# A change to a kernel

A Trainium2 kernel in raw Bass. Each change is traced through the code before it is run; then its result is given, and at the end why.

## The inputs

From the reference program:

~~~python
kernel_name = 'mk_vit_tower_d2_tok_img1024_r4_640e9c'
~~~

The reference program's inputs, by name, type and shape:

~~~text
x: float32 [64, 3, 128, 128]
L0_tok_W1: float32 [768, 256]
L0_tok_b1: float32 [256]
L0_tok_W2: float32 [256, 256]
L0_tok_b2: float32 [256]
L0_attn_Wq: float32 [256, 1024]
L0_attn_Wk: float32 [256, 1024]
L0_attn_Wv: float32 [256, 1024]
L0_attn_Wo: float32 [1024, 256]
L0_ffn_sh_gate: float32 [256, 128]
L0_ffn_sh_up: float32 [256, 128]
L0_ffn_sh_down: float32 [128, 256]
L0_ffn_r_gate: float32 [7, 256, 128]
L0_ffn_r_up: float32 [7, 256, 128]
L0_ffn_r_down: float32 [7, 128, 256]
L0_ffn_w_r: float32 [256, 7]
L0_ffn_b_r: float32 [7]
L0_ffn_routing_bias: float32 [7]
L1_attn_wq: float32 [256, 64]
L1_attn_bq: float32 [64]
L1_attn_wqc: float32 [64, 128]
L1_attn_bqc: float32 [128]
L1_attn_wqr: float32 [256, 128]
L1_attn_bqr: float32 [128]
L1_attn_wkv: float32 [256, 64]
L1_attn_bkv: float32 [64]
L1_attn_wkr: float32 [256, 128]
L1_attn_bkr: float32 [128]
L1_attn_wkc: float32 [64, 128]
L1_attn_bkc: float32 [128]
L1_attn_wv: float32 [64, 256]
L1_attn_bv: float32 [256]
L1_attn_wo: float32 [256, 256]
L1_attn_bo: float32 [256]
L1_ffn_router_weight: float32 [16, 256]
L1_ffn_router_bias: float32 [16]
L1_ffn_w_gate: float32 [16, 128, 256]
L1_ffn_w_up: float32 [16, 128, 256]
L1_ffn_w_down: float32 [16, 256, 128]
~~~

## The kernel

This version passes the check below. Parts that the changes do not touch are left out, as marked.

~~~python
import math
from contextlib import ExitStack
import numpy as np
import concourse.bass as bass
from concourse import mybir
F32 = mybir.dt.float32
F32R = mybir.dt.float32r
BF16 = mybir.dt.bfloat16
ALU = mybir.AluOpType
ACT = mybir.ActivationFunctionType
AX = mybir.AxisListType
P = 128
D = 256
KD = D // P
IMAGES = 64
SEQ = 64
TOKENS = IMAGES * SEQ
TILE = 512
TILES = TOKENS // TILE
BLOCKS = TOKENS // P
CH = TILE // P
IMG_T = TILE // SEQ
PATCH = 3 * 16 * 16
KP = PATCH // P
EPS = 1e-5
NEG = -1e30
HEADS = 16
PAIRS = HEADS // 2
DK0 = 64
DK1 = D // HEADS
QKV0 = HEADS * DK0
HB0 = QKV0 // P
INNER = 128
WCOLS = 2 * D + D
AT_DOWN = 2 * D
RING = 3
def most_blocks(tokens, top_k, experts):
    full = (tokens * top_k - experts) // P + experts
    return full + full % 2
CHUNKS0 = ((0, 12), (12, 24), (24, 32))
CHUNKS1 = ((0, 8), (8, 20), (20, 28), (28, 32))
MOVES0 = (("scatter", 0), ("scatter", 1), ("scatter", 2), ("weights", 0), ("gather", 0), ("gather", 1), ("gather", 2))
MOVES1 = (("scatter", 0), ("scatter", 1), ("scatter", 2), ("gather", 0), ("scatter", 3), ("gather", 1), ("gather", 2), ("gather", 3))
E0, E1 = 8, 16
SPLIT_EXPERTS = E1
GROUPS = 4
DVE_BN = 6
def is_first(i):
    return isinstance(i, int) and i == 0
def at_least(eng, sem, value):
    if not isinstance(value, int) or value > 0:
        eng.wait_ge(sem, value)
def hold(eng, sem, value):
    eng.wait_ge(sem, value)
    eng.nop(nofuse=True)
def looped(eng, n, body):
    body(0)
    with eng.Fori(1, n - 1) as i:
        body(i)
    body(n - 1, last=True)
def row_statistics(dve, core, st, stats, step, block, count):
    for c in range(count):
        last = dve.bn_stats(st[:, c, :], core.h[:, bass.ds(block + c, 1), :].rearrange("p a n -> p (a n)"))
    last.then_inc(stats, 1)
    hold(dve, stats, 3 * step + 1)
    for c in range(count):
        last = dve.bn_aggr(st[:, c, 0:2], st[:, c, :])
    last.then_inc(stats, 1)
    dve.wait_ge(stats, 3 * step + 2)
    dve.tensor_scalar(core.mv[:, bass.ds(block, count), :], st[:, :, 0:2], 1.0, None, ALU.mult).then_inc(stats, 1)
def product3(eng, out, lhs, rhs, start=True, stop=True):
    terms = ((0, 0), (0, 1), (1, 0))
    for n, (a, b) in enumerate(terms):
        mm = eng.matmul(out, lhs[a], rhs[b], start=start and n == 0, stop=stop and n == len(terms) - 1)
    return mm
class Core:
    def __init__(self, nc, ctx, dram):
        self.nc, self.ctx, self.dram = nc, ctx, dram
        self.early, self.spent = None, []
        sb = self.sb
        self.h = sb(ctx, "h", [P, BLOCKS, D])
        self.mv = sb(ctx, "mv", [P, BLOCKS, 2])
        self.var_eps, self.rstd = sb(ctx, "var_eps", [P, BLOCKS]), sb(ctx, "rstd", [P, BLOCKS])
        self.xn0 = sb(ctx, "xn0", [P, CH, D])
        self.ident = sb(ctx, "ident", [P, P])
        self.ident_bf = sb(ctx, "ident_bf", [P, P], BF16)
        self.mask = sb(ctx, "mask", [P, SEQ])
        self.mask_bf = sb(ctx, "mask_bf", [P, TILE], BF16)
        self.steps = sb(ctx, "steps", [P, P])
        self.before_bf = sb(ctx, "before_bf", [P, P], BF16)
        self.ones_bf = sb(ctx, "ones_bf", [P, P], BF16)
        widths = (E0, E1)
        self.wr = [[sb(ctx, f"wr_{part}{i}", [P, KD, n], F32R) for part in ("hi", "lo")] for i, n in enumerate(widths)]
        self.bias = [[sb(ctx, f"router_bias{i}{j}", [P, n]) for j in range(2)] for i, n in enumerate(widths)]
        self.norm = Norm(self)
    def sb(self, ctx, name, shape, dt=F32):
        return ctx.enter_context(self.nc.sbuf_tensor(name, shape, dt))
    def ps(self, ctx, name, shape):
        return ctx.enter_context(self.nc.psum_tensor(name, shape, F32))
    def sem(self, name):
        if self.early is None:
            return self.ctx.enter_context(self.nc.semaphore(name))
        self.spent.append(self.early.enter_context(self.nc.semaphore(name)))
        return self.spent[-1]
    def clear_spent(self, pool):
        numbers = sorted(handle.num for handle in self.spent)
        assert numbers == list(range(numbers[0], numbers[-1] + 1))
        pool.sem_clear(range(numbers[0], numbers[-1] + 1))
def patch_phase(core, stages, w_qk):
    nc, d = core.nc, core.dram
    with ExitStack() as ctx:
        sb = lambda name, shape, dt=F32: core.sb(ctx, "pa_" + name, shape, dt)
        sem = lambda name: core.sem("pa_" + name)
        w1_in, w2_in = sb("w1_in", [P, KP, D]), sb("w2_in", [P, KD, D])
        w1 = [sb("w1_hi", [P, KP, D], F32R), sb("w1_lo", [P, KP, D], F32R)]
        w2 = [sb("w2_hi", [P, KD, D], F32R), sb("w2_lo", [P, KD, D], F32R)]
        b1, b2, earlier = sb("b1", [P, KD]), sb("b2", [P, D]), sb("earlier", [P, P])
        x = [sb(f"x{i}", [P, KP, TILE]) for i in range(2)]
        xs = [[sb(f"x_hi{i}", [P, KP, TILE], F32R), sb(f"x_lo{i}", [P, KP, TILE], F32R)] for i in range(2)]
        act = sb("act", [P, KD, TILE])
        acts = [sb("act_hi", [P, KD, TILE], F32R), sb("act_lo", [P, KD, TILE], F32R)]
        st = sb("st", [P, CH, DVE_BN])
        p_hid = [core.ps(ctx, f"pa_hid{i}", [P, KD, TILE]) for i in range(2)]
        p_out = [core.ps(ctx, f"pa_out{i}", [P, CH, D]) for i in range(2)]
        w_in, c_in = sem("w_in"), sem("c_in")
        x_in = [sem("x_in0"), sem("x_in1")]
# ... lines 127 to 134 left out
        def _(sp):
            for k in range(KP):
                sp.dma_start(w1_in[:, k, :], d["W1"][:, k, :]).then_inc(first_in[k], 16)
                sp.dma_start(x[0][:, k, :], d["x"][0][:, k, :]).then_inc(first_in[k], 16)
            sp.dma_start(w2_in[:], d["W2"]).then_inc(w_in, 16)
            sp.dma_start(x[1][:], d["x"][1]).then_inc(x_in[1], 16)
            def load(u, t):
                sp.wait_ge(x_lo, t - 2)
                sp.dma_start(x[u][:], d["x"][bass.ds(t, 1)].rearrange("a p k n -> (a p) k n")).then_inc(x_in[u], 16)
            sp.wait_ge(first_lo, KP)
            sp.dma_start(x[0][:], d["x"][2]).then_inc(x_in[0], 16)
            with sp.Fori(1, TILES // 2 - 1) as t2:
                load(1, 2 * t2 + 1)
                load(0, 2 * t2 + 2)
            load(1, TILES - 1)
        @block.gpsimd
        def _(pool):
# ... lines 152 to 154 left out
        def _(act_e):
# ... lines 156 to 188 left out
        def _(dve):
# ... lines 190 to 228 left out
        def _(pe):
# ... lines 230 to 328 left out
def experts_phase(core, layer, experts, width, top_k, out=None, next_w=None):
    nc, d = core.nc, core.dram
    name = f"e{layer}_"
    with ExitStack() as ctx:
# ... lines 333 to 390 left out
        def _(sp):
            w_d = d[f"we{layer}"]
            for e in range(2):
                sp.dma_start(w_in[e][:], w_d[e]).then_inc(w_here[e], 16)
            with sp.Fori(1, experts // 2) as e2:
                for par in range(2):
                    sp.wait_ge(w_split, 2 * (2 * e2 + par - 1))
                    sp.dma_start(w_in[par][:], w_d[bass.ds(2 * e2 + par, 1)].rearrange("a p n -> (a p) n"))\
                        .then_inc(w_here[par], 16)
            if out is not None:
                for t in range(TILES):
                    sp.wait_ge(added, (experts - 1) * TILES + t + 2)
                    rows = slice(CH * t, CH * (t + 1))
                    sp.dma_start(out[:, rows, :], core.h[:, rows, :]).then_inc(stored, 16)
                sp.wait_ge(stored, 16 * TILES)
        @block.gpsimd
        def _(pool):
# ... lines 408 to 440 left out
        def _(act):
# ... lines 442 to 474 left out
        def _(dve):
# ... lines 476 to 613 left out
        def _(pe):
# ... lines 615 to 679 left out
class Pairs:
    def __init__(self, chunks, rooms, ahead, shared):
        own = lambda c: [("own", c, j) for j in range((chunks[c][1] - chunks[c][0]) // 2)]
        self.order = [pair for c in range(ahead) for pair in own(c)]
        for c in range(len(chunks)):
            late = own(c + ahead) if c + ahead < len(chunks) else []
            for j in range(rooms[c] // 2):
                self.order += [("sorted", c, j)] + late[j:j + 1]
        self.is_own = [kind == "own" for kind, _, _ in self.order]
        self.has_hidden = [shared or not own for own in self.is_own]
        self.owns = [sum(self.is_own[:i]) for i in range(len(self.order))]
        self.moves = [i - owns for i, owns in enumerate(self.owns)]
        self.hiddens = [sum(self.has_hidden[:i]) for i in range(len(self.order))]
        self.of_hidden = [i for i, has in enumerate(self.has_hidden) if has]
        self.of_move = [i for i, own in enumerate(self.is_own) if not own]
        self.first_move = self.of_move[0]
        self.moves_in = [sum(self.order[i][1] <= c for i in self.of_move) for c in range(len(chunks))]
        self.last_own = [max(i for i, pair in enumerate(self.order) if pair[:2] == ("own", c)) for c in range(len(chunks))]
    def steps(self, stage, step):
        i = step - stage
        return [i] if 0 <= i < len(self.order) else []
def routed_phase(core, layer, experts, width, top_k, chunks, ahead, moves, combine_step, out=None, next_w=None):
    nc, d = core.nc, core.dram
    name = f"e{layer}_"
    shared = layer == 0
    real = experts - 1 if shared else experts
    counts = [high - low for low, high in chunks]
    rooms = [most_blocks(count * P, top_k, real) for count in counts]
    count, room = max(counts), max(rooms)
    plan = Pairs(chunks, rooms, ahead, shared)
    total = len(plan.order) + 3
    at_w = 0
    groups = [(c, first) for c, (low, high) in enumerate(chunks) for first in range(low, high, 2)]
    LOADS, STORES = 4, 2
    with ExitStack() as ctx:
        sb = lambda n, shape, dt=F32: core.sb(ctx, name + n, shape, dt)
        sem = lambda n: core.sem(name + n)
        w = [sb("w_hi", [P, experts * WCOLS], F32R), sb("w_lo", [P, experts * WCOLS], F32R)]
        xn = sb("xn", [P, BLOCKS - CH, D])
        wr, bias = core.wr[layer], core.bias[layer]
        moved = [sb(f"moved{i}", [P, 2, D]) for i in range(LOADS)]
        xt = [[sb(f"xt_{part}{i}", [P, KD * 2 * P], F32R) for i in range(2)] for part in ("hi", "lo")]
        gated = [sb(f"gated{i}", [P, 2, INNER]) for i in range(2)]
        hid = [[sb(f"hid_{part}{i}", [P, 2 * P], F32R) for i in range(2)] for part in ("hi", "lo")]
        y = [sb(f"y{i}", [P, 2, D]) for i in range(STORES)]
        yg = [xn[:, 2 * top_k * i:2 * top_k * (i + 1), :] for i in range(RING)]
        comb_, scores_, vals_, above_, equal_, rank_, sel_, restart_ = (
            sb(n, [P, count, width]) for n in ("comb", "scores", "vals", "above", "equal", "rank", "sel", "restart"))
        restart_e_ = {n: sb(f"restart_e{n}", [P, width, n]) for n in sorted(set(counts))}
        inc_, slot_ = sb("inc", [P, width * count]), rank_[:].rearrange("p b e -> p (b e)")
        sel_bf_ = sb("sel_bf", [P, width * count], BF16)
        top_, tally_ = sb("top", [P, count, 8]), sb("tally", [P, count])
        nblk, cum, base, ones = (sb(n, [P, width]) for n in ("nblk", "cum", "base", "ones"))
        starts = sb("starts", [P, count])
        big = sb("big", [P, max(count * top_k * width, room * width)])
        weight = sb("weight", [P, BLOCKS, top_k])
        nth = sb("nth", [P, top_k])
        row_of = sb("row_of", [P, BLOCKS, top_k], mybir.dt.int32)
        expert_f = sb("expert_f", [1, room])
        expert_at = sb("expert_at", [1, len(chunks), room], mybir.dt.int32)
        if layer == 1:
            pick_ = [sb(f"pick{i}", [P, count, GROUPS]) for i in range(4)]
            wins = sb("wins", [P, BLOCKS, GROUPS])
        st = sb("st", [P, CH, DVE_BN])
        p_xt, p_gu, p_y = ([core.ps(ctx, name + f"p_{n}{i}", [P, TILE]) for i in range(2)] for n in ("xt", "gu", "y"))
        p_ht, p_small = core.ps(ctx, name + "p_ht", [P, TILE]), core.ps(ctx, name + "p_small", [P, TILE])
        p_lg = p_small[:, 0:2 * width]
        p_rank_, p_tot_ = (p_small[:, at:at + width * count] for at in (2 * width, 2 * width + width * count))
        norm = core.norm
        consts, w_first, w_here = sem("consts"), sem("w_first"), sem("w_here")
        xn_done, turned, xt_hi, xt_lo, projected = (sem(n) for n in ("xn_done", "turned", "xt_hi_done", "xt_lo_done", "projected"))
        logits, biased, sig, route, sel_ready, ranked, routed, known = (
            sem(n) for n in ("logits", "biased", "sig", "route", "sel_ready", "ranked", "routed", "known"))
        silu, valued, hid_turned, hid_hi, hid_lo, down, y_out, y_added = (
            sem(n) for n in ("silu", "valued", "hid_turned", "hid_hi_done", "hid_lo_done", "down", "y_out", "y_added"))
        scattered = [sem(f"scattered{c}") for c in range(len(chunks))]
        loaded = [sem(f"loaded{i}") for i in range(LOADS)]
        y_stored = [sem(f"y_stored{i}") for i in range(STORES)]
        gathered = [sem(f"gathered{i}") for i in range(RING)]
        rounds, combined, stored = sem("rounds"), sem("combined"), sem("stored")
        if next_w is not None:
            next_here, next_split, stats = [sem("next_here0"), sem("next_here1")], sem("next_split"), sem("stats")
        def own_rows(n):
            return core.xn0[:, n, :] if n < CH else xn[:, n - CH, :]
        def own_block(i):
            _, c, j = plan.order[i]
            return chunks[c][0] + 2 * j
        block = ctx.enter_context(nc.Block())
        @block.sync
        def _(sp):
            for first in range(experts - 1, -1, -1) if shared else range(0, experts, 4):
                few = 1 if shared else 4
                for part in range(2):
                    sp.dma_start(w[part][:, first * WCOLS:(first + few) * WCOLS].bitcast(F32).rearrange("p (a n) -> p a n", n=WCOLS),
                                 d["we_parts"][part, at_w + first:at_w + first + few].rearrange("a p n -> p a n"))\
                        .then_inc(w_first if shared and first == real else w_here, 16)
            def load(x):
                _, c, j = plan.order[plan.of_move[x]]
                if j == 0:
                    sp.wait_ge(scattered[c], 16 * counts[c] * top_k)
                if x >= LOADS:
                    sp.wait_ge(turned, plan.of_move[x - LOADS] + 1)
                sp.dma_start(moved[x % LOADS][:], d["rows"][c][2 * P * j:2 * P * (j + 1)].rearrange("(b p) n -> p b n", p=P))\
                    .then_inc(loaded[x % LOADS], 16)
            def store(x):
                _, c, j = plan.order[plan.of_move[x]]
                sp.wait_ge(y_out, x + 1)
                sp.dma_start(d["results"][c][2 * P * j:2 * P * (j + 1)].rearrange("(b p) n -> p b n", p=P), y[x % STORES][:])\
                    .then_inc(y_stored[x % STORES], 16)
            for x in range(-LOADS, len(plan.of_move) + 3):
                if 0 <= x + LOADS < len(plan.of_move):
                    load(x + LOADS)
                if 0 <= x - 3 < len(plan.of_move):
                    store(x - 3)
            if out is not None:
                for g, (_, first) in enumerate(groups):
                    sp.wait_ge(combined, g + 1)
                    sp.dma_start(out[:, first:first + 2, :], core.h[:, first:first + 2, :]).then_inc(stored, 16)
                sp.wait_ge(stored, 16 * len(groups))
        @block.gpsimd
        def _(pool):
            pool.memset(restart_[:], 1.0)
            for part in restart_e_.values():
                pool.memset(part[:], 1.0)
            pool.memset(ones[:], 1.0)
            if layer == 1:
                for g in range(GROUPS):
                    pool.memset(wins[:, :, g:g + 1], float(g))
            pool.memset(vals_[:], -1.0).then_inc(consts, 1)
            pool.wait_ge(consts, 1)
            pool.memset(restart_[:, :, 0:1], 0.0)
            for part in restart_e_.values():
                last = pool.memset(part[:, :, 0:1], 0.0)
            last.then_inc(consts, 1)
            if layer == 0:
                core.clear_spent(pool)
            def scatter(c):
                pool.wait_ge(routed, c + 1)
                for n in range(*chunks[c]):
                    for k in range(top_k):
                        pool.indirect_dma_start(out=d["rows"][c][0:rooms[c] * P],
                                                out_offset=bass.IndirectOffsetOnAxis(ap=row_of[:, n, k:k + 1], axis=0),
                                                in_=own_rows(n), in_offset=None, bounds_check=rooms[c] * P - 1,
                                                oob_is_err=False).then_inc(scattered[c], 16)
            def gather(c):
                if c == 0:
                    for sent in range(sum(high <= CH + 2 * top_k * RING or low < CH + 2 * top_k * RING for low, high in chunks)):
                        pool.wait_ge(scattered[sent], 16 * counts[sent] * top_k)
                for i in range(STORES):
                    pool.wait_ge(y_stored[i], 16 * sum(x % STORES == i for x in range(plan.moves_in[c])))
                for g, (of, first) in enumerate(groups):
                    if of != c:
                        continue
                    if g >= RING:
                        pool.wait_ge(combined, g - RING + 1)
                    for n in range(2):
                        for k in range(top_k):
                            pool.indirect_dma_start(out=yg[g % RING][:, n * top_k + k, :], out_offset=None,
                                                    in_=d["results"][c][0:rooms[c] * P],
                                                    in_offset=bass.IndirectOffsetOnAxis(ap=row_of[:, first + n, k:k + 1], axis=0),
                                                    bounds_check=rooms[c] * P - 1, oob_is_err=False).then_inc(gathered[g % RING], 16)
            for move, c in moves:
                if move == "scatter":
                    scatter(c)
                elif move == "gather":
                    gather(c)
                else:
                    split_pieces(pool, *next_w, d["wa1"], 4, next_here, next_split)
        @block.scalar
        def _(act):
            def turned_high(i):
                act.wait_ge(turned, i + 1)
                if i >= 2:
                    act.wait_ge(projected, i - 1)
                act.copy(xt[0][i % 2][:], p_xt[i % 2][:]).then_inc(xt_hi, 1)
            def gate(i):
                h = plan.hiddens[i]
                act.wait_ge(projected, i + 1)
                if h >= 2:
                    act.wait_ge(hid_turned, h - 1)
                act.activation(gated[h % 2][:], p_gu[h % 2][:].rearrange("p (b n) -> p b n", n=2 * INNER)[:, :, 0:INNER], ACT.Silu)\
                   .then_inc(silu, 1)
            def hidden_high(i):
                h = plan.hiddens[i]
                act.wait_ge(hid_turned, h + 1)
                if h >= 2:
                    act.wait_ge(down, h - 1)
                act.copy(hid[0][h % 2][:], p_ht[:, 0:2 * P]).then_inc(hid_hi, 1)
            def result(i):
                h, x = plan.hiddens[i], plan.moves[i]
                act.wait_ge(down, h + 1)
                if x >= STORES:
                    act.wait_ge(y_stored[x % STORES], 16 * (x // STORES))
                act.copy(y[x % STORES][:].rearrange("p b n -> p (b n)"), p_y[h % 2][:]).then_inc(y_out, 1)
            for s in range(total):
                for i in plan.steps(0, s):
                    turned_high(i)
                for i in plan.steps(1, s):
                    if plan.has_hidden[i]:
                        gate(i)
                for i in plan.steps(2, s):
                    if plan.has_hidden[i]:
                        hidden_high(i)
                for i in plan.steps(3, s):
                    if not plan.is_own[i]:
                        result(i)
                if s == 2:
                    norm.root(act, norm.LATE)
                for c in range(len(chunks)):
                    if s == plan.last_own[c] + 1:
                        if shared:
                            act.wait_ge(biased, c + 1)
                        else:
                            act.wait_ge(logits, plan.owns[plan.last_own[c]] + 1)
                        act.activation(scores_[:, 0:counts[c]], comb_[:, 0:counts[c]], ACT.Sigmoid).then_inc(sig, 1)
            if next_w is not None:
                norm.root(act, norm.EARLY)
        @block.vector
        def _(dve):
            then = Chain(dve, route)
            flat = lambda a: a.rearrange("p b e -> p (b e)")
            def normalise_pair(i):
                n = own_block(i)
                for m in (n, n + 1):
                    last = dve.tensor_scalar(own_rows(m), core.h[:, m, :], core.mv[:, m, 0:1], core.rstd[:, m:m + 1],
                                             ALU.subtract, ALU.mult)
                last.then_inc(xn_done, 1)
            def turned_low(i):
                dve.wait_ge(xt_hi, i + 1)
                dve.tensor_tensor(xt[1][i % 2][:], p_xt[i % 2][:], xt[0][i % 2][:].bitcast(F32), ALU.subtract).then_inc(xt_lo, 1)
            def take_logits(i):
                at = 2 * plan.order[i][2]
                dve.wait_ge(projected, i + 1)
                dve.tensor_tensor(comb_[:, at:at + 2, :], p_lg.rearrange("p (b e) -> p b e", e=width),
                                  bias[0][:].rearrange("p (b e) -> p b e", b=1).broadcast_to([P, 2, width]), ALU.add).then_inc(logits, 1)
            def hidden_values(i):
                h = plan.hiddens[i]
                dve.wait_ge(silu, h + 1)
                up = p_gu[h % 2][:].rearrange("p (b n) -> p b n", n=2 * INNER)[:, :, INNER:2 * INNER]
                dve.tensor_tensor(gated[h % 2][:], gated[h % 2][:], up, ALU.mult).then_inc(valued, 1)
            def hidden_low(i):
                h = plan.hiddens[i]
                dve.wait_ge(hid_hi, h + 1)
                dve.tensor_tensor(hid[1][h % 2][:], p_ht[:, 0:2 * P], hid[0][h % 2][:].bitcast(F32), ALU.subtract).then_inc(hid_lo, 1)
            def add_shared(i):
                n, h = own_block(i), plan.hiddens[i]
                dve.wait_ge(down, h + 1)
                rows = core.h[:, n:n + 2, :]
                dve.tensor_tensor(rows, rows, p_y[h % 2][:].rearrange("p (b n) -> p b n", n=D), ALU.add).then_inc(y_added, 1)
            def rows_of(c):
                return (part[:, 0:counts[c]] for part in (comb_, scores_, vals_, above_, equal_, rank_, sel_, restart_))
            def choose_groups(c):
                comb, scores, vals, *_ = rows_of(c)
                count = counts[c]
                pick = [part[:, 0:count] for part in pick_]
                dve.wait_ge(sig, c + 1)
                by_group = vals.rearrange("p b (g m) -> p b g m", g=GROUPS)
                member = lambda i: by_group[:, :, :, i]
                won = wins[:, chunks[c][0]:chunks[c][1], :]
                then(dve.tensor_tensor(vals, scores, bias[1][:].rearrange("p (c n) -> p c n", c=1).broadcast_to([P, count, width]), ALU.add))
                dve.tensor_tensor(pick[0], member(0), member(1), ALU.max)
                dve.tensor_tensor(pick[1], member(0), member(1), ALU.min)
                dve.tensor_tensor(pick[2], member(2), member(3), ALU.max)
                then(dve.tensor_tensor(pick[3], member(2), member(3), ALU.min))
                then(dve.tensor_tensor(pick[1], pick[1], pick[3], ALU.max))
                then(dve.tensor_tensor(pick[3], pick[0], pick[2], ALU.min))
                then(dve.tensor_tensor(pick[1], pick[1], pick[3], ALU.max))
                then(dve.tensor_tensor(pick[0], pick[0], pick[2], ALU.max))
                then(dve.tensor_tensor(pick[0], pick[0], pick[1], ALU.add))
                pairs = [(slice(0, GROUPS - far), slice(far, GROUPS), pick[far]) for far in range(1, GROUPS)]
                for low, high, beats in pairs:
                    last = dve.tensor_tensor(beats[:, :, low], pick[0][:, :, low], pick[0][:, :, high], ALU.is_ge)
                then(last)
                for low, high, beats in pairs:
                    then(dve.tensor_tensor(won[:, :, low], won[:, :, low], beats[:, :, low], ALU.add))
                    then(dve.tensor_tensor(won[:, :, high], won[:, :, high], beats[:, :, low], ALU.subtract))
                kept, outside = pick[1], pick[2]
# ... lines 957 to 1015 left out
            def weigh_experts(c):
                comb, scores, _, _, _, rank, sel, restart = rows_of(c)
# ... lines 1018 to 1099 left out
        def _(pe):
            columns = {}
            def find_expert(i, b):
                _, c, j = plan.order[i]
# ... lines 1104 to 1106 left out
            def turn_pair(i):
# ... lines 1108 to 1111 left out
                else:
                    x = plan.moves[i]
                    pe.wait_ge(loaded[x % LOADS], 16 * (x // LOADS + 1))
                    rows = [moved[x % LOADS][:, b, :] for b in range(2)]
# ... lines 1116 to 1121 left out
            def project(i):
                pe.wait_ge(xt_lo, i + 1)
                of_block = lambda k, b: [part[i % 2][:, (2 * k + b) * P:(2 * k + b + 1) * P] for part in xt]
                if plan.is_own[i]:
# ... lines 1126 to 1128 left out
                    if plan.order[i][1] > 0:
                        pe.wait_ge(routed, plan.order[i][1])
# ... lines 1131 to 1156 left out
            def down_product(i, finding):
                h = plan.hiddens[i]
                pe.wait_ge(hid_lo, h + 1)
                if h >= 2:
# ... lines 1161 to 1163 left out
                    else:
                        pe.wait_ge(y_out, plan.moves[j] + 1)
# ... lines 1166 to 1196 left out
class Banks:
    def __init__(self, full, free, order, base=(0, 0), absent=()):
        self.full, self.free, self.order, self.base, self.absent = full, free, order, base, absent
    def before(self, t, place):
        bank = self.order[place]
        same = lambda places: sum(self.order[n] == bank for n in places)
        if is_first(t):
            return self.base[bank] + same(n for n in range(place) if n not in self.absent)
        return t * same(range(len(self.order))) + self.base[bank] + same(range(place)) - same(self.absent)
    def wait_free(self, eng, t, place):
        at_least(eng, self.free[self.order[place]], self.before(t, place))
    def wait_full(self, eng, t, place):
        eng.wait_ge(self.full[self.order[place]], self.before(t, place) + 1)
    def wait_read(self, eng, t, place):
        eng.wait_ge(self.free[self.order[place]], self.before(t, place) + 1)
# ... lines 1212 to 1232 left out
def attention0_phase(core, w_in, w_qk):
    nc, d = core.nc, core.dram
    nb = HB0
    with ExitStack() as ctx:
# ... lines 1237 to 1266 left out
        def tail_before(c):
            bank = j.order[W[c]]
            return j.before(TILES, j.order.index(bank)) + sum(j.order[place] == bank for place in W[:c])
# ... lines 1270 to 1274 left out
        def _(sp):
            sp.wait_ge(e_free, 1)
            for e in range(SPLIT_EXPERTS):
                if e > 0:
                    sp.wait_ge(e_split, 2 * e)
                sp.dma_start(e_in, d["we"][e]).then_inc(e_here, 16)
                for part, have in ((0, e_hi), (1, e_lo[:])):
                    sp.wait_ge(e_split, 2 * e + 1 + part)
                    sp.dma_start(d["we_parts"][part, e], have.bitcast(F32)).then_inc(e_stored, 16)
                for c, first in blank[e * len(blank) // SPLIT_EXPERTS:(e + 1) * len(blank) // SPLIT_EXPERTS]:
                    sp.dma_start(d["rows"][c][first * P:(first + 8) * P].rearrange("(b p) n -> p b n", p=P),
                                 zero[:].rearrange("p (b n) -> p b n", b=1).broadcast_to([P, 8, D])).then_inc(filled, 16)
            sp.wait_ge(e_stored, 32 * SPLIT_EXPERTS)
            sp.wait_ge(filled, 16 * len(blank))
        @block.gpsimd
        def _(pool):
# ... lines 1291 to 1320 left out
        def _(act):
# ... lines 1322 to 1325 left out
            def projected(t, place, out):
                j.wait_full(act, t, place)
                bank = j.order[place]
# ... lines 1329 to 1364 left out
        def _(dve):
# ... lines 1366 to 1386 left out
            def add(t, c, tail=False):
                bank = j.order[W[c]]
# ... lines 1389 to 1396 left out
            def body(t, last=False):
# ... lines 1398 to 1427 left out
                if not is_first(t) and not last:
                    bank = j.order[W[3]]
# ... lines 1430 to 1437 left out
            for c in range(CH):
# ... lines 1439 to 1444 left out
                if c == 2:
                    bank = j.order[W[3]]
# ... lines 1447 to 1450 left out
        def _(pe):
            def queries_keys(t, b):
                for which, place in enumerate((Q[b], K[b])):
                    bank = j.order[place]
# ... lines 1455 to 1460 left out
            def values_in(t, n):
                c, half = n // 2, n % 2
                bank = j.order[V[n]]
# ... lines 1464 to 1503 left out
            def output(t, c, tail=False):
                bank = j.order[W[c]]
# ... lines 1506 to 1553 left out
def attention1_phase(core, w):
    nc, d = core.nc, core.dram
    with ExitStack() as ctx:
# ... lines 1557 to 1596 left out
        def _(pool):
# ... lines 1598 to 1635 left out
        def _(act):
# ... lines 1637 to 1662 left out
            def values_out(n, u):
                for i, place in enumerate(V):
                    bank = j.order[place]
# ... lines 1666 to 1725 left out
        def _(dve):
# ... lines 1727 to 1733 left out
            def rotate(n, i):
                place = Q_ROPE + i
                bank, table = j.order[place], (cos, sin)[i % 2]
# ... lines 1737 to 1828 left out
        def _(pe):
# ... lines 1830 to 1835 left out
            def from_rows(n, i):
                place = COMP + i
                bank = j.order[place]
# ... lines 1839 to 1845 left out
            def from_compressed(n):
                pe.wait_ge(comp_lo, n + 1)
                for place, at in ((QC, at_qc), (KC, at_kc)):
                    bank = j.order[place]
                    j.wait_free(pe, n, place)
                    product3(pe, p_j[:, bank, :], weights(at, P), [part[:, :, 0, :] for part in comps]).then_inc(j.full[bank], 1)
            def values_in(n):
                for half, place in enumerate(V):
                    bank = j.order[place]
# ... lines 1855 to 1982 left out
def build(nc, dram, out):
    with ExitStack() as ctx:
        core = Core(nc, ctx, dram)
        def attention_weights(sub, name):
            return ([core.sb(sub, f"{name}_in{i}", [P, PIECE]) for i in range(2)],
                    [core.sb(sub, f"{name}_{part}", [P, 4 * PIECE], F32R) for part in ("hi", "lo")])
# ... lines 1989 to 1999 left out
        routed_phase(core, 1, E1, 16, 4, CHUNKS1, 2, MOVES1, lambda g: 40 + 4 * g + (8 if g >= 4 else 0), out=out)
def kernel(**inputs):
# ... lines 2002 to 2033 left out
    dram = {k[3:]: nc.dram_tensor(k, v.shape, F32, kind="ExternalInput").ap() for k, v in arrays.items()}
    dram["we_parts"] = nc.dram_tensor("we_parts", (2, SPLIT_EXPERTS, P, WCOLS), F32).ap()
    rooms = [most_blocks((high - low) * P, 4, E1) * P for low, high in CHUNKS1]
    dram["rows"] = [nc.dram_tensor(f"rows{c}", (rows, D), F32).ap() for c, rows in enumerate(rooms)]
    dram["results"] = [nc.dram_tensor(f"results{c}", (rows, D), F32).ap() for c, rows in enumerate(rooms)]
# ... lines 2039 to 2041 left out
    return r.results[0]["out_h"].reshape(IMAGES, SEQ, D)
~~~

## The check

Each version is built for the chip and then run in the instruction-level simulator with its race detector on. The run must end, and the outputs must be finite and agree with the reference within bounds. A version can fail by a data race, a semaphore race, a deadlock, NaN or inf, wrong values, a read of memory that it has not written, or a refusal by the build. The simulator fills memory that was never written with NaN and refuses most reads of bytes that still belong to an earlier tile.

## Change 1, to the kernel above

~~~diff
--- before.py
+++ after.py
@@ -40,7 +40,7 @@
 CHUNKS0 = ((0, 12), (12, 24), (24, 32))
 CHUNKS1 = ((0, 8), (8, 20), (20, 28), (28, 32))
 MOVES0 = (("scatter", 0), ("scatter", 1), ("scatter", 2), ("weights", 0), ("gather", 0), ("gather", 1), ("gather", 2))
-MOVES1 = (("scatter", 0), ("scatter", 1), ("scatter", 2), ("gather", 0), ("scatter", 3), ("gather", 1), ("gather", 2), ("gather", 3))
+MOVES1 = (("scatter", 0), ("scatter", 1), ("gather", 0), ("scatter", 2), ("scatter", 3), ("gather", 1), ("gather", 2), ("gather", 3))
 E0, E1 = 8, 16
 SPLIT_EXPERTS = E1
 GROUPS = 4
~~~

### Trace

1. The diff has one hunk. `MOVES1` swaps its third and fourth entries, so `("gather", 0)` now stands before `("scatter", 2)`. Only `routed_phase` for layer 1 takes this tuple, through `for move, c in moves:` on the gpsimd queue. It touches the semaphores `scattered[c]`, `y_stored[i]`, `gathered[...]`, `combined` and `routed`, the SBUF tensor `xn` with its alias `yg`, and the DRAM tensors `rows` and `results`. No shape or allocation changes.

2. New Pool order for layer 1: scatter 0, scatter 1, gather 0, scatter 2, scatter 3, gather 1, gather 2, gather 3. `MOVES0` is unchanged, with all its scatters before its gathers.

3. Sizes for layer 1: `CHUNKS1` is (0,8), (8,20), (20,28), (28,32), so `counts` is [8, 12, 8, 4], with `top_k` 4, `CH = TILE // P` = 4 and `RING` 3. `yg[i]` is `xn[:, 8*i:8*i+8, :]`, so the three ring slots cover `xn` blocks 0 to 23. Through `own_rows(n)`, which gives `xn[:, n - CH, :]` for n at or above 4, those are token blocks 4 to 27. Gathers therefore overwrite the source rows of chunks 0 (in part), 1 and 2.

4. Question: does gather 0 now overwrite rows of chunk 2 that are not yet scattered? The guard is `if c == 0:` with `for sent in range(sum(high <= CH + 2 * top_k * RING or low < CH + 2 * top_k * RING for low, high in chunks))`. The bound is 4 + 2*4*3 = 28. Chunk 0: 8 <= 28, true. Chunk 1: 20 <= 28, true. Chunk 2: 28 <= 28, true. Chunk 3: 32 <= 28 false and 28 < 28 false. The sum is 3, so `sent` takes 0, 1 and 2. The overwrite cannot happen before chunk 2's scatters complete, so no data race opens here.

5. The same guard now has to be met. The Pool waits, in order:
   - `scattered[0]` >= 16*8*4 = 512.
   - `scattered[1]` >= 16*12*4 = 768.
   - `scattered[2]` >= 16*8*4 = 512.

   Scatter 0 issues 8*4 = 32 indirect DMAs, each with `.then_inc(scattered[c], 16)`, giving 512. Scatter 1 issues 48, giving 768. The first two waits can pass.

6. Who raises `scattered[2]`? The printed increment is in `scatter(c)` with c = 2, issued from this same gpsimd stream, and it stands after gather 0. The names `scattered` are created per phase by `sem(f"scattered{c}")`, and the other printed use is sync's `sp.wait_ge(scattered[c], ...)` in `load`, which only waits. Sync itself cannot supply the count.

7. Could the Pool run past its wait and issue scatter 2? The Trainium skill's architecture overview describes each engine as having its own instruction stream and program counter. Its DMA page says that semaphore waits for a DMA happen on the issuing sequencer before dispatch. A stopped gpsimd stream therefore never reaches the later `indirect_dma_start` calls. At this point `scattered[2]` is 0 against 512, on every schedule.

8. Consequences elsewhere: sync's `load(x)` for the first sorted pair of chunk 2 waits for `scattered[2]` and also stops. The loads for later pairs, and stores queued behind them, stop with it. `gathered` is never raised, so the combine work cannot proceed. `combined` then never reaches the values sync needs before it writes `out`. The run cannot end.

9. Would another fault be met first? Before the blocked wait, the Pool does only scatter 0 and scatter 1, with their unchanged `pool.wait_ge(routed, c + 1)` at 1 and 2, exactly as before. The gather DMAs of chunk 0 are never issued, nor is the `y_stored` wait after the guard reached. No access is newly unordered, and nothing is read unwritten. The builder gets the same instructions in another order, so no operand rule is touched.

10. Routing in the vector block is partly left out, but its part is to raise `routed`; no value of it helps the wait on `scattered[2]`. Nor would a faster `y_stored` help, since that wait comes later.

11. Weighing: the one finding is a self-wait on the gpsimd queue: `gather(0)` demands 512 on `scattered[2]`, while its only visible source is `scatter(2)` behind it in program order. It is certain on every schedule, and the race it might have hidden is kept shut by that same guard. The forecast is a deadlock in layer 1's routed phase.

Verdict before the run: it deadlocks (chance of passing: 1 in 100).

### Result

The version deadlocked.

~~~text
DeadlockException: Deadlock detected!
simulate(): machine quiescent with 17 timeline(s) still parked — deadlock:
  core 0 I-10517: parked on SemWait { wait: SyncWait { sync_type: semaphore, id: 249, ant_name: Some("e1_scattered2"), wait_mode: sem_ge_imm, wait_value: Some(512), wait_reg: None }, receive_overhead_ns: 8 }
  core 0 I-11537: parked on SemWait { wait: SyncWait { sync_type: semaphore, id: 230, ant_name: Some("e1_projected"), wait_mode: sem_ge_imm, wait_value: Some(52), wait_reg: None }, receive_overhead_ns: 4 }
  core 0 I-13074: parked on SemWait { wait: SyncWait { sync_type: semaphore, id: 162, ant_name: Some("e1_gathered0"), wait_mode: sem_ge_imm, wait_value: Some(128), wait_reg: None }, receive_overhead_ns: 7 }
[cut]
~~~

## Trying a fix

Steps 4 to 6 hold: `e1_scattered2` is held at 512 by `gather(0)` ahead of `scatter(2)`, and `e1_gathered0` at 128 is group 0's eight unissued gathers. Slot 2 of `yg` covers chunk 2's rows, so two slots, ending at block 20, must suffice.

~~~diff
--- before.py
+++ after.py
@@ -34,5 +34,5 @@
 WCOLS = 2 * D + D
 AT_DOWN = 2 * D
-RING = 3
+RING = 2
 def most_blocks(tokens, top_k, experts):
     full = (tokens * top_k - experts) // P + experts
~~~

The bound becomes 4 + 2*4*2 = 20, so the guard waits only for chunks 0 and 1, and slots 0 and 1 lie wholly in their rows. Groups 2 and 3 now wait for `combined` 1 and 2 before `scatter(2)`; those combines need only results of chunk 0, and their steps likely precede chunk 2's sorted pairs. The main risk is a left-out combine line that does not follow `RING`. Chance of passing: 88 in 100.

The patched version passed the check.

The pass confirms that with two ring slots `("gather", 0)` can stand before `("scatter", 2)`; the patched version was not run on a chip. The patch cures the fault. It gives up one gather group in flight. "held at 512" names the count that the Pool's wait asks for; the semaphore itself was still at 0. That the combines "need only results of chunk 0" guesses at left-out lines.

## Why change 1 failed

The rule comes from the code, with the Trainium skill's DMA page: a semaphore wait is served on the issuing sequencer before dispatch, so a queue cannot wait for an increment that its own later instruction is to bring. By it a chip would hang as well; that was not run. Before the change the same guard stood in `gather`, and the order of `MOVES1` had every scatter that it counts issued first.

The trace in hindsight. Steps 4 to 7 decided it, and their numbers recount correctly.

Step 9 is false in "the Pool does only scatter 0 and scatter 1": the stream first runs its memsets, with `pool.wait_ge(consts, 1)` between them. These are unchanged and do not alter the finding.

Step 5's "The first two waits can pass" and step 10 lean on left-out vector lines that raise `routed`. The run settles that the first two passed, since the parked wait on `e1_scattered2` is the Pool's.

Step 8 is false in that sync stops at the `load` of chunk 2's first sorted pair. That is move 24 + 32 = 56. The parked `e1_projected` at 52 shows that at most 51 pairs were projected, of which at most 35 are moves, so sync was held at `store(35)` or earlier by the stalled compute pipeline. The run cannot end all the same.

Step 4 took the three-chunk guard as given. It follows from `RING`: with two slots the limit is 20 and chunk 2 drops out, and the patched version passed with the order of the change kept.

To carry over. When moves on one in-order queue are reordered, evaluate each wait's count for the moved item, the boundary case of its comparison included, and check that every increment it needs is issued earlier on that queue or comes from another engine that does not itself wait for later work on the queue.
